# A change to a kernel

A Trainium2 kernel in raw Bass. Each change is traced through the code before it is run; then its result is given, and at the end why.

## The inputs

The reference program's inputs, by name, type and shape:

~~~text
x: float32 [4, 384, 48, 48]
L0_conv_conv_w: float32 [384, 1, 7, 7]
L0_conv_bn_gamma: float32 [384]
L0_conv_bn_beta: float32 [384]
L0_conv_bn_mean: float32 [384]
L0_conv_bn_var: float32 [384]
L0_conv_ln_gamma: float32 [384]
L0_conv_ln_beta: float32 [384]
L0_conv_qkv_w: float32 [1152, 384]
L0_conv_qkv_b: float32 [1152]
L0_conv_proj_w: float32 [384, 384]
L0_conv_proj_b: float32 [384]
L1_conv_dw_w: float32 [384, 1, 7, 7]
L1_conv_dw_b: float32 [384]
L1_conv_ln_g: float32 [384]
L1_conv_ln_b: float32 [384]
L1_conv_w1: float32 [384, 1536]
L1_conv_b1: float32 [1536]
L1_conv_grn_g: float32 [1536]
L1_conv_grn_b: float32 [1536]
L1_conv_w2: float32 [1536, 384]
L1_conv_b2: float32 [384]
~~~

## The kernel

This version passes the check below. Parts that the changes do not touch are left out, as marked.

~~~python
from contextlib import ExitStack
from itertools import product
import numpy as np
import concourse.bass as bass
from concourse import mybir
from concourse.alu_op_type import AluOpType as ALU
F32 = mybir.dt.float32
F32R = mybir.dt.float32r
ACT = mybir.ActivationFunctionType
AX = mybir.AxisListType
B, C, H, W = 4, 384, 48, 48
N = H * W
P = 128
CT = C // P
HEADS, HD = 8, 48
CHUNK = 384
NCH = N // CHUNK
FH = 4 * C
FT = FH // P
PR, PW = 8, 4
PS = PR * PW
PC = P // PS
PG = C // PC
RB, WB = H // PR, W // PW
RUN = RB * WB
TALL = (RB + 1) * WB
TAPS = 6 * PS
KS = 7
LATE = KS // 2
HALF_S = PS // 2
HALF_N = HALF_S * RUN
EARLY_S = LATE * PW
PIECES_0, PIECES_1 = 2, 1
assert HALF_N == 3 * CHUNK and EARLY_S < HALF_S
def f32(ap):
    return ap.bitcast(F32)
def f32r(ap):
    return ap.bitcast(F32R)
def shared_consts(nc, ctx):
    ident = ctx.enter_context(nc.sbuf_tensor("ident", [P, P], F32))
    ones = ctx.enter_context(nc.sbuf_tensor("ones", [P, P], F32))
    made = ctx.enter_context(nc.semaphore("consts_made"))
    with nc.Block() as block:
        @block.gpsimd
        def _(pool):
            pool.memset(ident[:], 0.0).then_inc(made, 1)
            pool.memset(ones[:], 1.0).then_inc(made, 1)
            pool.wait_ge(made, 2)
            pool.affine_select(out=ident[:], in_=ident[:], compare_op=ALU.not_equal, fill=1.0, base=0,
                               pattern=[[-1, P]], channel_multiplier=1).then_inc(made, 1)
    return ident, ones
def half_pieces(n):
    return ((HALF_S, PS, WB),) if n % 2 else ((0, EARLY_S, 0), (EARLY_S, HALF_S, WB))
def at_least(eng, sem, count):
    if not isinstance(count, int) or count > 0:
        eng.wait_ge(sem, count)
class SplitWeights:
    PIECE = 1152
    def __init__(self, nc, held, staged, tag, *sources):
        self.sources = sources
        widths = [w.shape[1] for w in sources]
        self.hi = [held.enter_context(nc.sbuf_tensor(f"{tag}_hi{n}", [P, w], F32R)) for n, w in enumerate(widths)]
        self.lo = [held.enter_context(nc.sbuf_tensor(f"{tag}_lo{n}", [P, w], F32R)) for n, w in enumerate(widths)]
        self.raw = [staged.enter_context(nc.sbuf_tensor(f"{tag}_raw{n}", [P, w], F32)) for n, w in enumerate(widths)]
        self.arrived = held.enter_context(nc.semaphore(f"{tag}_arrived"))
        self.rounded = held.enter_context(nc.semaphore(f"{tag}_rounded"))
        self.ready = held.enter_context(nc.semaphore(f"{tag}_ready"))
# ... lines 68 to 80 left out
def conv_stage(nc, tag, src, taps, affine, dst, beside, nb=B):
    BESIDE_AT = {8 * (i + 1): i for i in range(len(beside.cuts))}
    FETCH_AT = {g - 3: i for g, i in BESIDE_AT.items()}
    assert max(BESIDE_AT) < PG
    with ExitStack() as ctx:
        def sb(name, shape, dt=F32):
            return ctx.enter_context(nc.sbuf_tensor(f"{tag}_{name}", shape, dt))
        def psum(name, shape):
            return ctx.enter_context(nc.psum_tensor(f"{tag}_{name}", shape, F32))
        def sem(name):
            return ctx.enter_context(nc.semaphore(f"{tag}_{name}"))
# ... lines 92 to 119 left out
        def inner(t, k):
            return t[:, k, 1:WB + 1, 1:RB + 1, :]
        def within(g):
            return g < PG
        def uses(g, k):
            return (g - k) // 3
        block = ctx.enter_context(nc.Block())
        @block.sync
        def _(sp):
            def load_x(g):
                k = g % 3
                at_least(sp, x_lo_made, g - 2)
                sp.dma_start(x_raw[:, k].rearrange("p b r w -> p b (r w)"), src_v[g]).then_inc(x_in[k], 16)
            def load_taps(g):
                k = g % 3
                at_least(sp, band_lo_made, g - 2)
                if g < 3:
                    sp.wait_ge(raw_zeroed, g + 1)
                for c in range(PC):
                    rows = slice(c * PS, (c + 1) * PS)
                    sp.dma_start(band_raw[rows, k, c].rearrange("p o s -> p (o s)"), taps[g, rows]).then_inc(tap_in[k], 16)
            load_x(0)
            load_taps(0)
            sp.dma_start(par[:], affine).then_inc(par_in, 16)
            for g in range(1, PG):
                load_taps(g)
                load_x(g)
                if g in FETCH_AT:
                    beside.load(sp, FETCH_AT[g])
            for k in range(3):
                sp.wait_ge(stored[k], PG // 3 * 16)
        @block.scalar
        def _(act):
            def band(g, k):
                act.wait_ge(tap_in[k], (uses(g, k) + 1) * PC * 16)
                at_least(act, conv_done, g - 2)
                act.activation(band_hi[:, k], band_raw[:, k].rearrange("p c o s -> p o c s"), ACT.Copy).then_inc(band_hi_made, 1)
            def finish(g, k):
                act.wait_ge(conv_done, g + 1)
                at_least(act, stored[k], uses(g, k) * 16)
                act.activation(res[:, k].rearrange("p b r w -> p w r b"), acc[:, k, 0:nb * (RB + 1) * WB].rearrange(
                    "p (w r b) -> p w r b", r=RB + 1, b=nb), ACT.Identity,
                               scale=scale[:, bass.ds(g, 1)], bias=shift[:, bass.ds(g, 1)]).then_inc(res_made, 1)
            def store(g, k):
                act.wait_ge(res_made, g + 1)
                act.dma_start(dst_v[g], res[:, k].rearrange("p b r w -> p (b r w)")).then_inc(stored[k], 16)
            def body(g, k):
                if within(g + 1):
                    band(g + 1, (k + 1) % 3)
                if not isinstance(g, int) or g >= 2:
                    store(g - 2, (k + 1) % 3)
                act.wait_ge(x_in[k], uses(g, k) * 16 + 16)
                at_least(act, conv_done, g - 2)
                act.activation(inner(x_hi, k), x_raw[:, k].rearrange("p b r w -> p w r b"), ACT.Copy).then_inc(x_hi_made, 1)
                if g >= 1:
                    finish(g - 1, (k + 2) % 3)
                if g in BESIDE_AT:
                    beside.round(act, BESIDE_AT[g])
            band(0, 0)
            act.wait_ge(par_in, 16)
            act.wait_ge(zeroed, 2)
            if batch_norm:
                act.activation(tmp[:, 0], par[:, 3], ACT.Sqrt, bias=eps_bn[:, 0:1]).then_inc(bn_sd, 1)
            act.wait_ge(bn_dve, steps_bn)
            groups(act, body)
            finish(PG - 1, (PG - 1) % 3)
            for g in (PG - 2, PG - 1):
                store(g, g % 3)
        @block.vector
        def _(dve):
            def band(g, k):
                dve.wait_ge(band_hi_made, g + 1)
                at_least(dve, conv_done, g - 2)
                dve.tensor_tensor(band_lo[:, k], band_raw[:, k].rearrange("p c o s -> p o c s"), f32(band_hi[:, k]), ALU.subtract).then_inc(band_lo_made, 1)
            def body(g, k):
                at_least(dve, conv_done, g - 2)
                dve.wait_ge(x_hi_made, g + 1)
                dve.tensor_tensor(inner(x_lo, k), x_raw[:, k].rearrange("p b r w -> p w r b"), f32(inner(x_hi, k)),
                                  ALU.subtract).then_inc(x_lo_made, 1)
                if within(g + 1):
                    band(g + 1, (k + 1) % 3)
                if g - 1 in BESIDE_AT:
                    beside.low(dve, BESIDE_AT[g - 1])
            dve.memset(eps_bn[:], 1e-5)
            dve.memset(f32(x_hi[:]), 0.0).then_inc(zeroed, 1)
            dve.memset(f32(x_lo[:]), 0.0).then_inc(zeroed, 1)
            dve.wait_ge(par_in, 16)
            if batch_norm:
                dve.wait_ge(bn_sd, 1)
                dve.reciprocal(tmp[:, 1], tmp[:, 0]).then_inc(bn_dve, 1)
                dve.wait_ge(bn_dve, 1)
                dve.tensor_tensor(scale[:], par[:, 0], tmp[:, 1], ALU.mult).then_inc(bn_dve, 1)
                dve.wait_ge(bn_dve, 2)
                dve.tensor_tensor(tmp[:, 2], par[:, 2], scale[:], ALU.mult).then_inc(bn_dve, 1)
                dve.wait_ge(bn_dve, 3)
                dve.tensor_tensor(shift[:], par[:, 1], tmp[:, 2], ALU.subtract).then_inc(bn_dve, 1)
            else:
                dve.memset(scale[:], 1.0).then_inc(bn_dve, 1)
                dve.tensor_copy(shift[:], par[:, 0]).then_inc(bn_dve, 1)
            dve.wait_ge(zeroed, 2)
            band(0, 0)
            groups(dve, body)
        @block.gpsimd
        def _(pool):
            for k in range(3):
                pool.memset(band_raw[:, k], 0.0).then_inc(raw_zeroed, 1)
                pool.wait_ge(raw_zeroed, k + 1)
        @block.tensor
        def _(pe):
            def body(g, k):
                pe.wait_ge(band_hi_made, g + 1)
                pe.wait_ge(x_lo_made, g + 1)
                at_least(pe, res_made, g - 2)
                for j, (mat, x) in enumerate(((band_hi, x_hi), (band_hi, x_lo), (band_lo, x_hi))):
                    if j == 2:
                        pe.wait_ge(band_lo_made, g + 1)
                    for o in range(2):
                        for e in range(3):
                            last = pe.matmul(acc[:, k, 0:nb * (RB + 1) * WB],
                                             mat[:, k, (1 - o) * 3 + 2 - e].rearrange("p c s -> p (c s)"),
                                             x[:, k, e:e + WB, o:o + RB + 1, :].rearrange("p w r b -> p w (r b)"),
                                             start=j == 0 and o == 0 and e == 0, stop=j == 2 and o == 1 and e == 2)
                last.then_inc(conv_done, 1)
            groups(pe, body)
def qkv_stage(nc, ident, x, local, ln_g, ln_b, w, qb, kb, q_outs, k_outs, v_out, nb=B):
    S = nb * NCH
    NT = CHUNK // P
    OUTS = NT + 2 * CT
    with ExitStack() as ctx:
        def sb(name, shape, dt=F32):
            return ctx.enter_context(nc.sbuf_tensor(f"n_{name}", shape, dt))
        def psum(name, shape):
            return ctx.enter_context(nc.psum_tensor(f"n_{name}", shape, F32))
        def sem(name):
            return ctx.enter_context(nc.semaphore(f"n_{name}"))
# ... lines 255 to 286 left out
        def by_chunk(t):
            return t.rearrange("b (t p) n -> b p t n", p=P)
        xs = by_chunk(x)
        v_v = v_out.rearrange("b (s t p) n -> b s p t n", t=NT, p=P)
        L_PARTS = (PIECES_0 * CT * 16, PIECES_1 * CT * 16)
# ... lines 292 to 299 left out
        def now(it):
            return not isinstance(it, int) or it < S
        def earlier(it, d):
            return not isinstance(it, int) or d <= it < S + d
        @block.sync
        def _(sp):
            def cols(t, s):
                return t[s // NCH, :, :, (s % NCH) * CHUNK:(s % NCH + 1) * CHUNK]
            def local_half(n):
                k = n % 2
                at_least(sp, to_tok, (n - 1) * 6 * NT)
                for first, last, at in half_pieces(n):
                    for t in range(CT):
                        sp.dma_start(lc[:, k, t, (first - k * HALF_S) * RUN:(last - k * HALF_S) * RUN].rearrange(
                            "p (s n) -> p s n", n=RUN), local[t * P:(t + 1) * P, first:last, n // 2, at:at + RUN]).then_inc(l_in[k], 16)
            sp.dma_start(xc[:, 0], cols(xs, 0)).then_inc(x_in, 16)
            local_half(0)
            sp.dma_start(gam[:], ln_g.rearrange("(t p) -> p t", p=P), allow_slow_non_contiguous=True).then_inc(par_in, 16)
            sp.dma_start(bet[:], ln_b.rearrange("(t p) -> p t", p=P), allow_slow_non_contiguous=True).then_inc(par_in, 16)
            for i, src in ((0, qb), (1, kb)):
                sp.dma_start(qk_bias[:, i], src.rearrange("(t p) -> p t", p=P), allow_slow_non_contiguous=True).then_inc(par_in, 16)
            for it in range(S + 3):
                if 1 <= it < S:
                    at_least(sp, x_in, it * 16)
                    at_least(sp, to_tok, (2 * it - 3) * NT)
                    sp.dma_start(xc[:, it % 2], cols(xs, it)).then_inc(x_in, 16)
                if it % 3 == 1 and it // 3 + 1 < 2 * nb:
                    local_half(it // 3 + 1)
                if it >= 3:
                    s = it - 3
                    at_least(sp, v_stored, s * 16)
                    sp.wait_ge(out_taken, s * OUTS + NT)
                    sp.dma_start(v_v[s // NCH, s % NCH], v[:, s % 2].rearrange("p t h two d -> p t (h two d)")).then_inc(v_stored, 16)
                    at_least(sp, k_stored, s * 32)
                    sp.wait_ge(out_taken, s * OUTS + NT + CT)
                    for part, out in ((k_hi, k_outs[0]), (k_lo, k_outs[1])):
                        sp.dma_start(cols(by_chunk(out), s), f32(part[:, s % 2])).then_inc(k_stored, 16)
                    at_least(sp, q_stored, s * 32)
                    sp.wait_ge(q_lo_made, (s + 1) * CT)
                    for part, out in ((q_hi, q_outs[0]), (q_lo, q_outs[1])):
                        sp.dma_start(cols(by_chunk(out), s), f32(part[:, s % 2])).then_inc(q_stored, 16)
            sp.wait_ge(v_stored, S * 16)
            sp.wait_ge(k_stored, S * 32)
            sp.wait_ge(q_stored, S * 32)
# ... lines 344 to 376 left out
            def body(it, j):
                k, s = j % 2, it - 2
                begins, ends = now(it), earlier(it, 2)
                if begins:
                    statistics(it * 2)
                if ends:
                    v_low(s, j, 0)
                if begins:
                    inverse(it * 2)
                    normal(0, j, 0)
                if ends:
                    v_low(s, j, 1)
                if begins:
                    normal(0, j, 1)
                    normal(0, j, 2)
                if ends:
                    v_low(s, j, 2)
                if begins:
                    statistics(it * 2 + 1)
                if ends:
                    k_low(s, j, 0)
                if begins:
                    inverse(it * 2 + 1)
                    normal(1, j, 0)
                if ends:
                    k_low(s, j, 1)
                if begins:
                    normal(1, j, 1)
                    normal(1, j, 2)
                if ends:
                    k_low(s, j, 2)
                    at_least(dve, q_lo_made, (s - 1) * CT)
                    for t in range(CT):
                        dve.wait_ge(l_full_made, s * CT + t + 1)
                        dve.wait_ge(out_done, s * OUTS + NT + CT + t + 1)
                        dve.scalar_tensor_tensor(out=q_full[:, k, t], in0=slot(j, NT + CT + t), scalar=qk_bias[:, 0, t:t + 1],
                                                 in1=l_full[:, k, t], op0=ALU.add, op1=ALU.add).then_inc(out_taken, 1)
# ... lines 414 to 439 left out
            def body(it, j):
                s, n = it - 2, it - 1
                k, m = j % 2, (j + 1) % 2
                begins, turns, ends = now(it), earlier(it, 1), earlier(it, 2)
                if ends:
                    v_high(s, j, 0)
                if begins:
                    deviation(it * 2)
                if ends:
                    v_high(s, j, 1)
                    v_high(s, j, 2)
                if turns:
                    at_least(act, lo_made, (n - 1) * CT)
                    at_least(act, out_done, (n - 1) * OUTS)
                    for t in range(CT):
                        affine(full[:, m, t], n * 2, t).then_inc(full_made, 1)
                        if t < CT - 1:
                            high(n, m, t)
                if ends:
                    k_high(s, j, 0)
                if turns:
                    high(n, m, CT - 1)
                if begins:
                    deviation(it * 2 + 1)
                if it == 0:
                    act.wait_ge(par_in, 64)
                if ends:
                    k_high(s, j, 1)
                    k_high(s, j, 2)
                if turns:
                    at_least(act, out_taken, (n - 1) * OUTS)
                    for t in range(CT):
                        affine(l_full[:, m, t], n * 2 + 1, t).then_inc(l_full_made, 1)
                if ends:
                    at_least(act, q_stored, (s - 1) * 32)
                    for t in range(CT):
                        act.wait_ge(out_taken, s * OUTS + NT + CT + t + 1)
                        act.activation(q_hi[:, k, t], q_full[:, k, t], ACT.Copy).then_inc(q_hi_made, 1)
            chunks(act, body)
        @block.gpsimd
        def _(pool):
            def body(it, j):
                s, n = it - 2, it - 1
                k, m = j % 2, (j + 1) % 2
                if earlier(it, 1):
                    at_least(pool, out_done, (n - 1) * OUTS)
                    for t in range(CT):
                        pool.wait_ge(hi_made, n * CT + t + 1)
                        pool.tensor_tensor(lo[:, m, t], full[:, m, t], f32(hi[:, m, t]), ALU.subtract).then_inc(lo_made, 1)
                if earlier(it, 2):
                    at_least(pool, q_stored, (s - 1) * 32)
                    for t in range(CT):
                        pool.wait_ge(q_hi_made, s * CT + t + 1)
                        pool.tensor_tensor(q_lo[:, k, t], q_full[:, k, t], f32(q_hi[:, k, t]), ALU.subtract).then_inc(q_lo_made, 1)
            chunks(pool, body)
        @block.tensor
        def _(pe):
            def tokens(u, src, first):
                at_least(pe, normed, u * NT)
                for t in range(NT):
                    for c in range(CT):
                        at = first + t * P
                        last = pe.transpose(ps_tok[:, t, c * P:(c + 1) * P], src[:, c, at:at + P], ident[:])
                    last.then_inc(to_tok, 1)
            def channels(u, which, k):
                pe.wait_ge(normed, u * NT + NT)
                for c in range(CT):
                    for t in range(NT):
                        last = pe.transpose(ps_ch[:, c, t * P:(t + 1) * P], nrm[:, which, k, t, c * P:(c + 1) * P], ident[:])
                    last.then_inc(to_ch, 1)
            def outs(s, j, those):
                k = j % 2
                for n in those:
                    at_least(pe, out_taken, s * OUTS + n - 1)
                    into = ps_out[:, (j * OUTS + n) % 2, 0:C]
                    if n < NT:
                        tok = slice(n * P, (n + 1) * P)
                        for i, (xp, wp) in enumerate(((hi, wv_hi), (lo, wv_hi), (hi, wv_lo))):
                            for c in range(CT):
                                last = pe.matmul(into, xp[:, k, c, tok], wp[:, c, :],
                                                 start=i == 0 and c == 0, stop=i == 2 and c == CT - 1)
                    else:
                        first = (n - NT - CT) * P if n >= NT + CT else C + (n - NT) * P
                        for i, (wp, xp) in enumerate(((wqk_hi, hi), (wqk_hi, lo), (wqk_lo, hi))):
                            for c in range(CT):
                                last = pe.matmul(into, wp[:, c, first:first + P], xp[:, k, c],
                                                 start=i == 0 and c == 0, stop=i == 2 and c == CT - 1)
                    last.then_inc(out_done, 1)
            def body(it, j):
                s, n = it - 2, it - 1
                if now(it):
                    pe.wait_ge(x_in, it * 16 + 16)
                    tokens(it * 2, xc[:, j % 2], 0)
                if earlier(it, 2):
                    if it == 2:
                        pe.wait_ge(w.ready, len(w.cuts))
                    pe.wait_ge(hi_made, s * CT + CT)
                    pe.wait_ge(lo_made, s * CT + CT)
                    outs(s, j, range(NT))
                if earlier(it, 1):
                    at_least(pe, l_full_made, n * CT)
                    channels(n * 2, 0, (j + 1) % 2)
                if now(it):
                    half = j // 3
                    pe.wait_ge(l_in[half], (it // NCH + 1) * L_PARTS[half])
                    tokens(it * 2 + 1, lc[:, half], j % 3 * CHUNK)
                if earlier(it, 2):
                    outs(s, j, range(NT, NT + CT))
                if earlier(it, 1):
                    pe.wait_ge(full_made, n * CT + CT)
                    channels(n * 2 + 1, 1, (j + 1) % 2)
                if earlier(it, 2):
                    outs(s, j, range(NT + CT, OUTS))
            chunks(pe, body)
def attend_stage(nc, ident, q_in, k_in, v_in, out, nb=B):
    NHEAD = nb * HEADS
    KT = N // P
    PAIRS = KT // 2
    STEPS = NCH * PAIRS
    LAG = 4
    SLOTS = 6
    QT = N // P
    HQ = QT // 2
    UNITS = QT * (NCH // 2)
    assert UNITS == STEPS and (2 * STEPS) % SLOTS == 0
    ROW = 2 * HD
    KB = 64
    MROW = KB + HD
    MAX_FROM = 12
    FOLD_0_AT = MAX_FROM + UNITS // 2 + 1
    FOLD_1_AT = MAX_FROM + 1
    TURN_LAG = 4
    MADE = 5
    AHEAD = STEPS - MAX_FROM
    HALF = STEPS // 2
    COMB_AT = {PAIRS * c + PAIRS - 1 + LAG + 2: c for c in range(NCH)}
    LO_DVE = [n for n in range(STEPS) if n % 2 == 1]
    ON_DVE = {n: i for i, n in enumerate(LO_DVE)}
    ON_POOL = {n: i for i, n in enumerate(n for n in range(STEPS) if n not in ON_DVE)}
    with ExitStack() as ctx:
        def sb(name, shape, dt=F32):
            return ctx.enter_context(nc.sbuf_tensor(f"a_{name}", shape, dt))
        def psum(name, shape):
            return ctx.enter_context(nc.psum_tensor(f"a_{name}", shape, F32))
        def sem(name):
            return ctx.enter_context(nc.semaphore(f"a_{name}"))
        q = sb("q", [P, 2, N], F32R)
        k_hi = sb("k_hi", [P, 2, N], F32R)
        k_lo = sb("k_lo", [P, 2, N], F32R)
        v = sb("v", [P, 2, KT, ROW + 2], F32R)
        e_full = sb("e_full", [P, SLOTS, 2, CHUNK])
        e_hi = sb("e_hi", [P, SLOTS, 2, CHUNK], F32R)
        e_lo = sb("e_lo", [P, SLOTS, 2, CHUNK], F32R)
        o_t = sb("o_t", [ROW + 1, 2, CHUNK])
        r_sum = sb("r_sum", [P, 2, 3])
        o_tok = sb("o_tok", [P, 2, 3, HD])
        mx_part = sb("mx_part", [P, 2, QT, NCH])
        mx = sb("mx", [P, 2, QT])
        mx_row = sb("mx_row", [HQ, 2, P])
        comb = sb("comb", [ROW + 1, HD + 1])
        ps_s = psum("ps_s", [P, 2, 2, 512])
        ps_o = psum("ps_o", [P, 512])
        ps_m = psum("ps_m", [P, 2, 512])
        ps_x = psum("ps_x", [P, 512])
        q_k_hi_in, k_lo_in, v_in_sem = sem("q_k_hi_in"), sem("k_lo_in"), sem("v_arrived")
        made_pool, made_dve, made_k_lo, made_q = sem("made_pool"), sem("made_dve"), sem("made_k_lo"), sem("made_q")
        mx_done = [sem("mx_done_even"), sem("mx_done_odd")]
        mx_red = [sem("mx_red_even"), sem("mx_red_odd")]
        mx_fin = sem("mx_fin")
        row_turned, row_out, row_in = sem("row_turned"), sem("row_out"), [sem("row_in0"), sem("row_in1")]
        s_done, e_made = sem("s_done"), sem("e_made")
        e_hi_made, lo_dve, lo_pool = sem("e_hi_made"), sem("lo_dve"), sem("lo_pool")
        o_done, o_out, comb_done, r_made, o_made, stored = (sem("o_done"), sem("o_out"), sem("comb_done"),
                                                            sem("r_made"), sem("o_made"), sem("stored"))
        def by_head(t):
            return t.rearrange("b (h d) n -> b h d n", d=HD)
        qh_v, ql_v, kh_v, kl_v = (by_head(t) for t in (*q_in, *k_in))
        v_v = v_in.rearrange("b (t p) (h n) -> b h p t n", p=P, h=HEADS)
        out_v = out.rearrange("b (c t p) (h d) -> b h c p t d", p=P, t=3, d=HD)
        def wait_lo(eng, h, n):
            if n in ON_POOL:
                at_least(eng, lo_pool, h * len(ON_POOL) + ON_POOL[n] + 1)
            else:
                at_least(eng, lo_dve, h * len(ON_DVE) + ON_DVE[n] + 1)
        def slot(par, n):
            return (par * STEPS + n) % SLOTS
        def back(h, n, d):
            return (h, n - d) if n >= d else (h - 1, n - d + STEPS)
        def bodies(body, eng):
            body(-1, 1, main=False, prev=False, nxt=True)
            body(0, 0, main=True, prev=False, nxt=True)
            for h in range(1, NHEAD - 1):
                body(h, h % 2, main=True, prev=True, nxt=True)
            body(NHEAD - 1, 1, main=True, prev=True, nxt=False)
            body(NHEAD, 0, main=False, prev=True, nxt=False)
        def max_bank(h, u):
            if isinstance(h, int) and h == 0 and u < AHEAD and u % 3:
                return ps_s[:, u % 3 - 1, :, 0:CHUNK]
            return ps_m[:, :, 0:CHUNK]
        def max_unit(h, par, n, main, nxt):
            if n >= MAX_FROM and nxt:
                return h + 1, 1 - par, n - MAX_FROM
            if n < MAX_FROM and main:
                return h, par, n + STEPS - MAX_FROM
            return None
        block = ctx.enter_context(nc.Block())
        @block.sync
        def _(sp):
            def load(g):
                b, h = g // HEADS, g % HEADS
                sp.wait_ge(q_k_hi_in, g * 64)
                at_least(sp, s_done, (g - 1) * STEPS)
                if g == 1:
                    sp.wait_ge(made_dve, MADE)
                    sp.wait_ge(made_q, 2)
                for first_row, src in ((0, qh_v), (KB, ql_v)):
                    sp.dma_start(f32(k_hi[first_row:first_row + HD, g % 2]), kh_v[b, h]).then_inc(q_k_hi_in, 16)
                    sp.dma_start(f32(q[first_row:first_row + HD, g % 2]), src[b, h]).then_inc(q_k_hi_in, 16)
                sp.wait_ge(k_lo_in, g * 32)
                if g == 1:
                    sp.wait_ge(made_k_lo, 4)
                for first_row in (0, KB):
                    sp.dma_start(f32(k_lo[first_row:first_row + HD, g % 2]), kl_v[b, h]).then_inc(k_lo_in, 16)
                sp.wait_ge(v_in_sem, g * 16)
                at_least(sp, o_done, (g - 1) * STEPS)
                sp.dma_start(f32(v[:, g % 2, :, 0:ROW]), v_v[b, h]).then_inc(v_in_sem, 16)
            sp.wait_ge(made_dve, 2)
            sp.dma_start(f32(k_hi[0:HD, 0]), kh_v[0, 0]).then_inc(q_k_hi_in, 16)
            sp.wait_ge(made_q, 1)
            sp.dma_start(f32(q[0:HD, 0]), qh_v[0, 0]).then_inc(q_k_hi_in, 16)
            sp.wait_ge(made_k_lo, 2)
            sp.wait_ge(q_k_hi_in, 64)
            sp.dma_start(f32(k_lo[0:HD, 0]), kl_v[0, 0]).then_inc(k_lo_in, 16)
            sp.dma_start(f32(v[:, 0, :, 0:ROW]), v_v[0, 0]).then_inc(v_in_sem, 16)
            def row(h, half):
                sp.wait_ge(row_out, h * 2 + half + 1)
                sp.dma_start(f32(q[MROW:MROW + 1, h % 2, half * (N // 2):(half + 1) * (N // 2)]).rearrange(
                    "o (t p) -> o t p", p=P), mx_row[:, half]).then_inc(row_in[half], 16)
            def store(h, c):
                sp.wait_ge(o_made, h * NCH + c + 1)
                at_least(sp, stored, (h * NCH + c) * 16)
                sp.dma_start(out_v[h // HEADS, h % HEADS, c], o_tok[:, c % 2]).then_inc(stored, 16)
            row(0, 0)
            for h in range(NHEAD):
                if h + 1 < NHEAD:
                    load(h + 1)
                if h:
                    store(h - 1, NCH - 1)
                row(h, 1)
                for c in range(NCH - 1):
                    if c == 3 and h + 1 < NHEAD:
                        row(h + 1, 0)
                    store(h, c)
            store(NHEAD - 1, NCH - 1)
            sp.wait_ge(stored, NHEAD * NCH * 16)
        @block.gpsimd
        def _(pool):
            for g in range(2):
                pool.memset(f32(q[32:64, g]), 0.0).then_inc(made_q, 1)
                pool.memset(f32(k_lo[32:64, g]), 0.0).then_inc(made_k_lo, 1)
                pool.memset(f32(k_lo[96:128, g]), 0.0).then_inc(made_k_lo, 1)
                pool.wait_ge(made_k_lo, g * 2 + 2)
            pool.memset(comb[:], 0.0).then_inc(made_pool, 1)
            pool.wait_ge(made_pool, 1)
            pool.affine_select(out=comb[:, 0:HD], in_=comb[:, 0:HD], compare_op=ALU.not_equal, fill=1.0, base=0,
                               pattern=[[-1, HD]], channel_multiplier=1).then_inc(made_pool, 1)
            pool.wait_ge(made_pool, 2)
            pool.affine_select(out=comb[:], in_=comb[:], compare_op=ALU.not_equal, fill=1.0, base=-HD,
                               pattern=[[-1, HD + 1]], channel_multiplier=1).then_inc(made_pool, 1)
            def body(h, par, main, prev, nxt):
                for n in range(STEPS):
                    if main and n in ON_POOL:
                        pool.wait_ge(e_hi_made, h * STEPS + n + 1)
                        at_least(pool, o_done, h * STEPS + n - SLOTS + 1)
                        e = slot(par, n)
                        pool.tensor_tensor(e_lo[:, e], e_full[:, e], f32(e_hi[:, e]), ALU.subtract).then_inc(lo_pool, 1)
            bodies(body, pool)
        @block.scalar
        def _(act):
            def hi_of(h, par, n):
                act.wait_ge(e_made, h * STEPS + n + 1)
                at_least(act, o_done, h * STEPS + n - SLOTS + 1)
                act.activation(e_hi[:, slot(par, n)], e_full[:, slot(par, n)], ACT.Copy).then_inc(e_hi_made, 1)
            def take_out(h, c):
                act.wait_ge(o_done, h * STEPS + PAIRS * (c + 1))
                at_least(act, comb_done, h * NCH + c - 1)
                act.activation(o_t[:, c % 2], ps_o[0:ROW + 1, 0:CHUNK], ACT.Copy).then_inc(o_out, 1)
            def row_of_maxima(h, par, half):
                act.wait_ge(row_turned, h * 2 + half + 1)
                at_least(act, row_in[half], h * 16)
                act.activation(f32r(mx_row[:, half]), ps_x[0:HQ, 0:P], ACT.Copy, scale=-1.0).then_inc(row_out, 1)
            act.wait_ge(made_dve, 2)
            act.dma_start(f32(k_hi[KB:KB + HD, 0]), kh_v[0, 0]).then_inc(q_k_hi_in, 16)
            act.dma_start(f32(q[KB:KB + HD, 0]), ql_v[0, 0]).then_inc(q_k_hi_in, 16)
            act.wait_ge(made_k_lo, 2)
            act.wait_ge(q_k_hi_in, 64)
            act.dma_start(f32(k_lo[KB:KB + HD, 0]), kl_v[0, 0]).then_inc(k_lo_in, 16)
            def body(h, par, main, prev, nxt):
                for n in range(STEPS):
                    c, r = divmod(n - LAG - 1, PAIRS)
                    if main and n >= LAG + PAIRS and r == PAIRS - 1:
                        take_out(h, c)
                    if prev and n == LAG:
                        take_out(h - 1, NCH - 1)
                    if main:
                        act.wait_ge(s_done, h * STEPS + n + 1)
                        p_h, p_n = back(h, n, SLOTS)
                        if prev or n >= SLOTS:
                            wait_lo(act, p_h, p_n)
                        act.activation(e_full[:, slot(par, n)], ps_s[:, n % 2, :, 0:CHUNK], ACT.Exp,
                                       scale=float(HD) ** -0.5).then_inc(e_made, 1)
                        if n >= 1:
                            hi_of(h, par, n - 1)
                    if n == 0 and prev:
                        hi_of(h - 1, 1 - par, STEPS - 1)
                    if nxt and n == FOLD_0_AT + TURN_LAG:
                        row_of_maxima(h + 1, 1 - par, 0)
                    if main and n == FOLD_1_AT + TURN_LAG:
                        row_of_maxima(h, par, 1)
            bodies(body, act)
        @block.vector
        def _(dve):
            for g in range(2):
                dve.memset(f32(k_hi[32:64, g]), 1.0).then_inc(made_dve, 1)
                dve.memset(f32(k_hi[96:128, g]), 1.0).then_inc(made_dve, 1)
            dve.memset(f32(v[:, :, :, ROW:ROW + 1]), 1.0).then_inc(made_dve, 1)
            def lo_of(h, par, n):
                dve.wait_ge(e_hi_made, h * STEPS + n + 1)
                at_least(dve, o_done, h * STEPS + n - SLOTS + 1)
                e = slot(par, n)
                dve.tensor_tensor(e_lo[:, e], e_full[:, e], f32(e_hi[:, e]), ALU.subtract).then_inc(lo_dve, 1)
            def maxima(h, par, u):
                t, pair = divmod(u, NCH // 2)
                if u == 0:
                    at_least(dve, mx_fin, (h - 1) * 2)
                dve.wait_ge(mx_done[u % 2], h * HALF + u // 2 + 1)
                dve.tensor_reduce(mx_part[:, par, t, 2 * pair:2 * pair + 2], max_bank(h, u), AX.X,
                                  ALU.max).then_inc(mx_red[u % 2], 1)
            def fold(h, par, half):
                tiles = slice(half * HQ, (half + 1) * HQ)
                for odd in range(2):
                    dve.wait_ge(mx_red[odd], h * HALF + ((half + 1) * HALF + 1 - odd) // 2)
                at_least(dve, row_turned, (h - 1) * 2)
                dve.tensor_reduce(mx[:, par, tiles], mx_part[:, par, tiles], AX.X, ALU.max).then_inc(mx_fin, 1)
            def normalise(h, c):
                dve.wait_ge(comb_done, h * NCH + c + 1)
                at_least(dve, o_made, h * NCH + c - 1)
                sums = ps_x[:, 0:3 * (HD + 1)].rearrange("p (t d) -> p t d", d=HD + 1)
                dve.reciprocal(r_sum[:, c % 2, :].unsqueeze(2), sums[:, :, HD:HD + 1]).then_inc(r_made, 1)
                dve.wait_ge(r_made, h * NCH + c + 1)
                at_least(dve, stored, (h * NCH + c - 1) * 16)
                dve.tensor_tensor(o_tok[:, c % 2], sums[:, :, 0:HD],
                                  r_sum[:, c % 2, :].unsqueeze(2).to_broadcast([P, 3, HD]), ALU.mult).then_inc(o_made, 1)
            def body(h, par, main, prev, nxt):
                for n in range(STEPS):
                    unit = max_unit(h, par, n, main, nxt)
                    if unit is not None:
                        maxima(*unit)
                    if prev and n < 2 and n - 2 + STEPS in ON_DVE:
                        lo_of(h - 1, 1 - par, n - 2 + STEPS)
                    if main and n >= 2 and n - 2 in ON_DVE:
                        lo_of(h, par, n - 2)
                    if main and n in COMB_AT:
                        normalise(h, COMB_AT[n])
                    if prev and n + STEPS in COMB_AT:
                        normalise(h - 1, COMB_AT[n + STEPS])
                    if nxt and n == FOLD_0_AT:
                        fold(h + 1, 1 - par, 0)
                    if main and n == FOLD_1_AT:
                        fold(h, par, 1)
            bodies(body, dve)
        @block.tensor
        def _(pe):
            pe.wait_ge(made_pool, 3)
            pe.wait_ge(made_dve, 2)
            pe.wait_ge(made_q, 1)
            pe.wait_ge(made_k_lo, 4)
            free = [None]
            def take_ps_x(sem_, count):
                if free[0] is not None:
                    at_least(pe, *free[0])
                free[0] = (sem_, count)
            def maxima(h, par, u):
                t, pair = divmod(u, NCH // 2)
                if u == 0:
                    pe.wait_ge(q_k_hi_in, (h + 1) * 64)
                held = u - 3 if isinstance(h, int) and h == 0 and u < AHEAD else u - 1
                at_least(pe, mx_red[held % 2], h * HALF + held // 2 + 1)
                bank = max_bank(h, u)
                for half in range(2):
                    k0 = (2 * pair + half) * CHUNK
                    last = pe.matmul(bank[:, half], q[0:MROW, par, t * P:(t + 1) * P],
                                     k_hi[0:MROW, par, k0:k0 + CHUNK], start=True, stop=True)
                last.then_inc(mx_done[u % 2], 1)
            def scores(h, par, n):
                c, r = divmod(n, PAIRS)
                cols = slice(c * CHUNK, (c + 1) * CHUNK)
                if n == 0:
                    pe.wait_ge(k_lo_in, (h + 1) * 32)
                if n in (0, HALF):
                    pe.wait_ge(row_in[n // HALF], (h + 1) * 16)
                at_least(pe, e_made, h * STEPS + n - 1)
                if isinstance(h, int) and h == 0 and n < 2:
                    for odd in range(2):
                        pe.wait_ge(mx_red[odd], AHEAD // 2)
                for t in range(2):
                    keys = slice((2 * r + t) * P, (2 * r + t + 1) * P)
                    for part in (k_hi, k_lo):
                        last = pe.matmul(ps_s[:, n % 2, t, 0:CHUNK], part[0:MROW + 1, par, keys], q[0:MROW + 1, par, cols],
                                         start=part is k_hi, stop=part is k_lo)
                last.then_inc(s_done, 1)
            def products(h, par, n):
                c, r = divmod(n, PAIRS)
                if n == 0:
                    pe.wait_ge(v_in_sem, (h + 1) * 16)
                if r == 0:
                    at_least(pe, o_out, h * NCH + c)
                pe.wait_ge(e_hi_made, h * STEPS + n + 1)
                wait_lo(pe, h, n)
                for j, part in enumerate((e_hi, e_lo)):
                    for t in range(2):
                        last = pe.matmul(ps_o[0:ROW + 1, 0:CHUNK], v[:, par, 2 * r + t, 0:ROW + 1], part[:, slot(par, n), t],
                                         start=r == 0 and j == 0 and t == 0, stop=r == PAIRS - 1 and j == 1 and t == 1)
                last.then_inc(o_done, 1)
            def combine(h, c):
                take_ps_x(o_made, h * NCH + c + 1)
                pe.wait_ge(o_out, h * NCH + c + 1)
                for t in range(3):
                    last = pe.matmul(ps_x[:, t * (HD + 1):(t + 1) * (HD + 1)], o_t[:, c % 2, t * P:(t + 1) * P],
                                     comb[:], start=True, stop=True)
                last.then_inc(comb_done, 1)
            def turn(h, par, half):
                take_ps_x(row_out, h * 2 + half + 1)
                pe.wait_ge(mx_fin, h * 2 + half + 1)
                pe.transpose(ps_x[0:HQ, 0:P], mx[:, par, half * HQ:(half + 1) * HQ], ident[:]).then_inc(row_turned, 1)
            def body(h, par, main, prev, nxt):
                if prev:
                    free[0] = (o_made, (h - 1) * NCH + NCH - 1)
                for n in range(STEPS):
                    if main:
                        scores(h, par, n)
                    unit = max_unit(h, par, n, main, nxt)
                    if unit is not None:
                        maxima(*unit)
                    if main and n in COMB_AT:
                        combine(h, COMB_AT[n])
                    if prev and n + STEPS in COMB_AT:
                        combine(h - 1, COMB_AT[n + STEPS])
                    if nxt and n == FOLD_0_AT + TURN_LAG:
                        turn(h + 1, 1 - par, 0)
                    if main and n == FOLD_1_AT + TURN_LAG:
                        turn(h, par, 1)
                    if prev and n < LAG:
                        products(h - 1, 1 - par, n - LAG + STEPS)
                    if main and n >= LAG:
                        products(h, par, n - LAG)
            bodies(body, pe)
def project_stage(nc, ident, o, w, v_bias, p_bias, x, y, nb=B):
    S = nb * NCH
    T3 = CHUNK // P
    with ExitStack() as ctx:
        def sb(name, shape, dt=F32):
            return ctx.enter_context(nc.sbuf_tensor(f"p_{name}", shape, dt))
        def psum(name, shape):
            return ctx.enter_context(nc.psum_tensor(f"p_{name}", shape, F32))
        def sem(name):
            return ctx.enter_context(nc.semaphore(f"p_{name}"))
        w_hi, w_lo = (part[2][:].rearrange("p (t n) -> p t n", t=CT) for part in (w.hi, w.lo))
        vb = sb("vb", [P, CT])
        pb = sb("pb", [P, CT])
        o_tok = sb("o_tok", [P, 2, T3, C])
        res = sb("res", [P, 3, CT, CHUNK])
        o_hi = sb("o_hi", [P, 2, CT, CHUNK], F32R)
        o_lo = sb("o_lo", [P, 2, CT, CHUNK], F32R)
        yt = sb("yt", [P, 2, CT, CHUNK])
        ps_t = psum("ps_t", [P, CT, 512])
        ps_y = psum("ps_y", [P, CT, 512])
        par_in, o_in, res_in, turned = sem("par_in"), sem("o_in"), sem("res_in"), sem("turned")
        hi_made, lo_made, y_done, y_made, stored = (sem("hi_made"), sem("lo_made"), sem("y_done"), sem("y_made"),
                                                    sem("stored"))
        o_v = o.rearrange("b (s t p) c -> (b s) p t c", t=T3, p=P)
        x_v = x.rearrange("b (t p) n -> b p t n", p=P)
        y_v = y.rearrange("b (t p) n -> b p t n", p=P)
        block = ctx.enter_context(nc.Block())
        @block.sync
        def _(sp):
            sp.dma_start(vb[:], v_bias.rearrange("(t p) -> p t", p=P), allow_slow_non_contiguous=True).then_inc(par_in, 16)
            sp.dma_start(pb[:], p_bias.rearrange("(t p) -> p t", p=P), allow_slow_non_contiguous=True).then_inc(par_in, 16)
            for it in range(S + 2):
                if it < S:
                    at_least(sp, o_in, it * 16)
                    at_least(sp, turned, (it - 1) * CT)
                    sp.dma_start(o_tok[:, it % 2], o_v[it]).then_inc(o_in, 16)
                    at_least(sp, res_in, it * 16)
                    at_least(sp, y_made, (it - 2) * CT)
                    sp.dma_start(res[:, it % 3], x_v[it // NCH, :, :, (it % NCH) * CHUNK:(it % NCH + 1) * CHUNK]).then_inc(res_in, 16)
                if it >= 2:
                    s = it - 2
                    at_least(sp, stored, s * 16)
                    sp.wait_ge(y_made, s * CT + CT)
                    sp.dma_start(y_v[s // NCH, :, :, (s % NCH) * CHUNK:(s % NCH + 1) * CHUNK], yt[:, s % 2]).then_inc(stored, 16)
            sp.wait_ge(stored, S * 16)
        @block.scalar
        def _(act):
            act.wait_ge(par_in, 32)
            for it in range(S):
                at_least(act, y_done, (it - 1) * CT)
                for t in range(CT):
                    act.wait_ge(turned, it * CT + t + 1)
                    act.activation(o_hi[:, it % 2, t], ps_t[:, t, 0:CHUNK], ACT.Identity,
                                   bias=vb[:, t:t + 1]).then_inc(hi_made, 1)
        @block.vector
        def _(dve):
            dve.wait_ge(par_in, 32)
            for it in range(S + 1):
                if it < S:
                    for t in range(CT):
                        dve.wait_ge(hi_made, it * CT + t + 1)
                        dve.scalar_tensor_tensor(out=o_lo[:, it % 2, t], in0=ps_t[:, t, 0:CHUNK], scalar=vb[:, t:t + 1],
                                                 in1=f32(o_hi[:, it % 2, t]), op0=ALU.add,
                                                 op1=ALU.subtract).then_inc(lo_made, 1)
                if it >= 1:
                    s = it - 1
                    at_least(dve, stored, (s - 1) * 16)
                    dve.wait_ge(res_in, (s + 1) * 16)
                    for t in range(CT):
                        dve.wait_ge(y_done, s * CT + t + 1)
                        dve.scalar_tensor_tensor(out=yt[:, s % 2, t], in0=ps_y[:, t, 0:CHUNK], scalar=pb[:, t:t + 1],
                                                 in1=res[:, s % 3, t], op0=ALU.add, op1=ALU.add).then_inc(y_made, 1)
        @block.tensor
        def _(pe):
            pe.wait_ge(w.ready, len(w.cuts))
            def turn(s, k):
                pe.wait_ge(o_in, (s + 1) * 16)
                at_least(pe, lo_made, s * CT)
                for c in range(CT):
                    for t in range(T3):
                        last = pe.transpose(ps_t[:, c, t * P:(t + 1) * P], o_tok[:, k, t, c * P:(c + 1) * P], ident[:])
                    last.then_inc(turned, 1)
            def mul(s, k):
                pe.wait_ge(lo_made, (s + 1) * CT)
                for m in range(CT):
                    at_least(pe, y_made, (s - 1) * CT + m + 1)
                    for j, (wp, op) in enumerate(((w_hi, o_hi), (w_hi, o_lo), (w_lo, o_hi))):
                        for c in range(CT):
                            last = pe.matmul(ps_y[:, m, 0:CHUNK], wp[:, c, m * P:(m + 1) * P], op[:, k, c],
                                             start=j == 0 and c == 0, stop=j == 2 and c == CT - 1)
                    last.then_inc(y_done, 1)
            turn(0, 0)
            for it in range(1, S):
                turn(it, it % 2)
                mul(it - 1, (it - 1) % 2)
            mul(S - 1, (S - 1) % 2)
def mlp_stage(nc, ident, ones, src, ln_g, ln_b, w, b1, grn_g, grn_b, b2, y, out, nb=B):
    with ExitStack() as ctx:
        def sb(name, shape, dt=F32):
            return ctx.enter_context(nc.sbuf_tensor(f"m_{name}", shape, dt))
        def psum(name, shape):
            return ctx.enter_context(nc.psum_tensor(f"m_{name}", shape, F32))
        def sem(name):
            return ctx.enter_context(nc.semaphore(f"m_{name}"))
        NF = NCH * FT
        NC3 = NCH * CT
        w1_hi, w1_lo = (part[0][:].rearrange("p (t n) -> p t n", t=CT) for part in (w.hi, w.lo))
        w2_hi, w2_lo = (part[1][:].rearrange("p (t n) -> p t n", t=FT) for part in (w.hi, w.lo))
        hid = sb("hid", [P, FT, N])
        io = sb("io", [P, CT, CHUNK])
        full = sb("full", [P, CT, CHUNK])
        x_hi, x_lo = sb("x_hi", [P, CT, CHUNK], F32R), sb("x_lo", [P, CT, CHUNK], F32R)
        h_hi, h_lo = sb("h_hi", [P, 2, CHUNK], F32R), sb("h_lo", [P, 2, CHUNK], F32R)
        junk = sb("junk", [P, CHUNK])
        par = sb("par", [P, 3, FT])
        bias2, gam, bet = sb("bias2", [P, CT]), sb("gam", [P, CT]), sb("bet", [P, CT])
        sq = sb("sq", [P, FT, NCH])
        tot, gx, nx, gn, scale = (sb(n, [P, FT]) for n in ("tot", "gx", "nx", "gn", "scale"))
        mean = sb("mean", [P, 3])
        NT = CHUNK // P
        st, mv, sd, rstd, eps = sb("st", [P, NT, 6]), sb("mv", [P, NT, 2]), sb("sd", [P, NT]), sb("rstd", [P, NT]), sb("eps", [P, 1])
        ps_h, ps_y, ps_ln = psum("ps_h", [P, 3, 512]), psum("ps_y", [P, CT, 512]), psum("ps_ln", [P, 2, 512])
        ps_sum = ps_ln[:, 1, 0:FT]
        par_in, raw_in, res_in = sem("par_in"), sem("raw_in"), sem("res_in")
        to_tok, stats, sd_made, rs_made, normed, to_ch, full_made, eps_made = (sem(n) for n in (
            "to_tok", "stats", "sd_made", "rs_made", "normed", "to_ch", "full_made", "eps_made"))
        x_free, x_hi_made, x_mid_made, x_lo_made = sem("x_free"), sem("x_hi_made"), sem("x_mid_made"), sem("x_lo_made")
        h_done, h_made, sq_made = sem("h_done"), sem("h_made"), sem("sq_made")
        tot_made, gx_made, gsum_done, grn_step = sem("tot_made"), sem("gx_made"), sem("gsum_done"), sem("grn_step")
        scaled, h_hi_made, h_lo_made = sem("scaled"), sem("h_hi_made"), sem("h_lo_made")
        h_used, y_done, y_made, stored = sem("h_used"), sem("y_done"), sem("y_made"), sem("stored")
        USES = FT - 1
        TOK_AT, SD_AT, NORMAL_AT = 2, 2, 3
        CH_AT = {7: 0, 8: 1, 9: 2}
        X_AT = {2: 0, 3: 1, 4: 2}
        NEXT_LN, NEXT_X = 3, 4
        NEXT_STATS, NEXT_SD, NEXT_NORMAL = {2: 0, 3: 1, 4: 2}, 5, {6: 0, 7: 1, 8: 2}
        NEXT_CH = {9: 0, 10: 1, 11: 2}
        def slot_used(eng, b, n):
            c, f = divmod(n - 2, FT)
            if n < 2:
                at_least(eng, y_done, b * NC3)
            elif f == FT - 1:
                eng.wait_ge(y_done, (b * NCH + c + 1) * CT)
            else:
                eng.wait_ge(h_used, (b * NCH + c) * USES + f + 1)
        GRN = 6
        def pieces(c):
            found, at = [], c * CHUNK
            while at < (c + 1) * CHUNK:
                s, r = divmod(at, RUN)
                shift = 0 if s < EARLY_S else WB
                if r or (s + 1) * RUN > (c + 1) * CHUNK:
                    upto = min((s + 1) * RUN, (c + 1) * CHUNK)
                    found.append((at - c * CHUNK, s, s + 1, shift + r, shift + r + upto - at))
                else:
                    last = min((c + 1) * CHUNK // RUN, EARLY_S if s < EARLY_S else PS)
                    upto = last * RUN
# ... lines 1055 to 1057 left out
        PIECES = [len(pieces(c)) * CT * 16 for c in range(NCH)]
# ... lines 1059 to 1063 left out
        def raw_of(u):
            return io if u % NCH > 1 else early_raw[u % NCH]
# ... lines 1066 to 1072 left out
        def _(sp):
            def raw(u):
                b, c = divmod(u, NCH)
                if c:
                    sp.wait_ge(to_tok, u * 3)
                if c == 2:
                    at_least(sp, stored, b * NCH * 16)
                for at, s0, s1, n0, n1 in pieces(c):
                    for t in range(CT):
                        sp.dma_start(raw_of(u)[:, t, at:at + (s1 - s0) * (n1 - n0)].rearrange("p (s n) -> p s n", n=n1 - n0),
                                     src[t * P:(t + 1) * P, s0:s1, b, n0:n1]).then_inc(raw_in, 16)
            def results(b):
                for c in range(NCH):
                    if c == 0:
                        sp.wait_ge(to_tok, (b + 1) * NC3)
                    at_least(sp, stored, (b * NCH + c) * 16)
                    sp.dma_start(io[:], y_v[b, c]).then_inc(res_in, 16)
                    sp.wait_ge(y_made, b * NC3 + (c + 1) * CT)
                    sp.dma_start(out_v[b, c], io[:]).then_inc(stored, 16)
                    if c == 1 and b + 1 < nb:
                        sp.wait_ge(h_lo_made, b * NF + 2 * FT)
                        raw((b + 1) * NCH)
                    if c == NEXT_X and b + 1 < nb:
                        raw((b + 1) * NCH + 1)
            raw(0)
            for part, v in ((gam, ln_g), (bet, ln_b), (bias2, b2)):
                sp.dma_start(part[:], v.rearrange("(t p) -> p t", p=P), allow_slow_non_contiguous=True).then_inc(par_in, 16)
            for i, v in enumerate((b1, grn_g, grn_b)):
                sp.dma_start(par[:, i], v.rearrange("(t p) -> p t", p=P), allow_slow_non_contiguous=True).then_inc(par_in, 16)
            raw(1)
            for b in range(nb):
                for c in range(2, NCH):
                    raw(b * NCH + c)
                results(b)
            sp.wait_ge(stored, nb * NCH * 16)
# ... lines 1108 to 1356 left out
def build(nc, a, out):
    def scratch(name, shape):
        return nc.dram_tensor(name, shape, F32, kind="Internal").ap()
# ... lines 1360 to 1377 left out
def kernel(**inputs):
# ... lines 1379 to 1383 left out
    def by_group(table):
        return np.broadcast_to(table.reshape(-1, PG, PC).transpose(2, 0, 1)[:, None], (PC, PS, table.shape[0], PG)).reshape(P, -1, PG)
# ... lines 1386 to 1415 left out
    aps = {k: nc.dram_tensor("in_" + k, v.shape, F32, kind="ExternalInput").ap() for k, v in arrays.items()}
    out = nc.dram_tensor("out", (B, C, N), F32, kind="ExternalOutput").ap()
# ... lines 1418 to 1421 left out
~~~

## The check

Each version is built for the chip and then run in the instruction-level simulator with its race detector on. The run must end, and the outputs must be finite and agree with the reference within bounds. A version can fail by a data race, a semaphore race, a deadlock, NaN or inf, wrong values, a read of memory that it has not written, or a refusal by the build. The simulator fills memory that was never written with NaN and refuses most reads of bytes that still belong to an earlier tile.

## Change 1, to the kernel above

~~~diff
--- before.py
+++ after.py
@@ -694,11 +694,13 @@
             sp.wait_ge(stored, NHEAD * NCH * 16)
         @block.gpsimd
         def _(pool):
-            for g in range(2):
+            def pad(g):
                 pool.memset(f32(q[32:64, g]), 0.0).then_inc(made_q, 1)
                 pool.memset(f32(k_lo[32:64, g]), 0.0).then_inc(made_k_lo, 1)
                 pool.memset(f32(k_lo[96:128, g]), 0.0).then_inc(made_k_lo, 1)
+                pool.wait_ge(made_q, g + 1)
                 pool.wait_ge(made_k_lo, g * 2 + 2)
+            pad(0)
             pool.memset(comb[:], 0.0).then_inc(made_pool, 1)
             pool.wait_ge(made_pool, 1)
             pool.affine_select(out=comb[:, 0:HD], in_=comb[:, 0:HD], compare_op=ALU.not_equal, fill=1.0, base=0,
@@ -706,6 +708,8 @@
             pool.wait_ge(made_pool, 2)
             pool.affine_select(out=comb[:], in_=comb[:], compare_op=ALU.not_equal, fill=1.0, base=-HD,
                                pattern=[[-1, HD + 1]], channel_multiplier=1).then_inc(made_pool, 1)
+            pool.wait_ge(made_pool, 3)
+            pad(1)
             def body(h, par, main, prev, nxt):
                 for n in range(STEPS):
                     if main and n in ON_POOL:
@@ -813,7 +817,7 @@
             pe.wait_ge(made_pool, 3)
             pe.wait_ge(made_dve, 2)
             pe.wait_ge(made_q, 1)
-            pe.wait_ge(made_k_lo, 4)
+            pe.wait_ge(made_k_lo, 2)
             free = [None]
             def take_ps_x(sem_, count):
                 if free[0] is not None:
@@ -851,6 +855,7 @@
             def products(h, par, n):
                 c, r = divmod(n, PAIRS)
                 if n == 0:
+                    pe.wait_ge(made_dve, MADE)
                     pe.wait_ge(v_in_sem, (h + 1) * 16)
                 if r == 0:
                     at_least(pe, o_out, h * NCH + c)
~~~

### Trace

1. Hunks, in order.
 - Pool pads: `for g in range(2)` becomes `def pad(g)`, with the same three memsets (`q[32:64, g]`, `k_lo[32:64, g]`, `k_lo[96:128, g]`), a new `pool.wait_ge(made_q, g + 1)` and then the old `made_k_lo` wait. `pad(0)` is called before `comb`.
 - After the second `affine_select`: `pool.wait_ge(made_pool, 3)`, then `pad(1)`.
 - PE preamble: the `made_k_lo` wait drops from 4 to 2.
 - `products`: at `n == 0`, a new `pe.wait_ge(made_dve, MADE)` with `MADE = 5`.
 - No buffer, shape or bank changes.

2. Pool counts by hand.
 - `pad(0)`: `made_q` 0→1, `made_k_lo` 0→2, and the waits ask for 1 and 2.
 - `comb`: `made_pool` 1, 2, 3 with waits 1, 2, and now 3.
 - `pad(1)`: `made_q` 2, `made_k_lo` 4, and the waits ask for 2 and 4.
 - Every wait on this queue is fed by earlier instructions of the same queue, and none depends on another engine. The Pool preamble therefore always ends, and `body` follows it.

3. Can PE's `made_k_lo >= 2` be met by the wrong increments? Increments 3 and 4 are issued only after `pool.wait_ge(made_k_lo, g * 2 + 2)` has passed with g = 0. Value 2 thus means exactly the two slot-0 memsets. SP and ACT already use the same threshold, `wait_ge(made_k_lo, 2)`, for their slot-0 loads. The count is unambiguous.

4. What does PE read of slot 0, and who wrote it?
 - `maxima(0)` reads `q[0:112, 0]` and `k_hi[0:112, 0]`. Rows 48–63 are pads; PE holds `made_q` 1 and `made_dve` 2, and `q_k_hi_in` 64 covers the loaded rows.
 - `scores(0)` also reads `k_lo[0:113, 0]`. Rows 48–63 and 112 are pads under `made_k_lo` 2; rows 0–47 and 64–111 arrive under `k_lo_in` 32.
 - The loads overlapping pads at rows 32–47 and 96–111 wait for `made_k_lo` 2 first, so the zeros cannot overwrite data.
 - Slot 0 is fully written and ordered.

5. Does PE reach slot 1 before `pad(1)` now that the wait for 4 is gone? The first slot-1 use is `maxima(1, ...)`, in body(0) from n = 12, and its u = 0 waits `q_k_hi_in >= 128`. Those 64 extra counts come from `load(1)`, issued after `sp.wait_ge(made_dve, MADE)` and `sp.wait_ge(made_q, 2)`. The q pad and the `k_hi` ones therefore precede it. The Trainium skill's DMA page says only the full semaphore increment means that the data landed, and 128 is the full count, because `load(1)` waits for 64 before adding its four times 16.

6. `k_lo` slot 1: `scores(1, ..., 0)` waits `k_lo_in >= 64`. The two DMAs giving 32→64 are issued after `sp.wait_ge(made_k_lo, 4)`. So the zeros in rows 48–63 and row 112 of slot 1 are ordered before PE through SP. Rows 64–111 are loaded over the pad only after the pad is done, and row 112 keeps its zero. The removed PE wait was redundant for slot 1.

7. Can `pad(1)`, now later, clash with slot-0 work in flight? It writes `q[32:64, 1]`, `k_lo[32:64, 1]` and `k_lo[96:128, 1]`; PE, SP and ACT at that time touch index 0 of the second dimension, which is disjoint free bytes. The maxima-row DMA into slot 1, `row(1, 0)`, goes to partition 112 of q, outside 32–63, and SP issues it after `load(1)`. No shared byte is left unordered.

8. The GpSimd page warns that consecutive Pool instructions do not order its cores. `comb`'s steps already have waits between them, and `pad(1)` writes other tensors. The new waits for `made_q` and `made_pool` 3 only tighten the queue.

9. Could `made_dve >= 5` stall PE? DVE issues two memsets for each of two slots plus the v column: 5, all before any wait. For h = 0 the wait orders the ones column `v[:, :, :, ROW:ROW+1]` ahead of the first product; for later heads it holds at once. The v loads write columns 0 to ROW−1 only, so the ones persist.

10. Does delaying `pad(1)` form a cycle? SP's `load(1)` stands after `row(0, 0)`, which needs ACT's `row_out`, then PE's turn, then DVE's fold. Those need only slot-0 data and `made_pool` 3, which precedes `pad(1)`. Pool needs none of them to run `pad(1)`. No cycle forms.

11. Weighing: operands and engines are unchanged, and some lines of other stages are left out but untouched. The riskiest access is PE's slot-1 `k_lo` read in `scores(1)`, closed by `if g == 1: sp.wait_ge(made_k_lo, 4)` ahead of the DMA that raises `k_lo_in` to 64. A pass is forecast.

Verdict before the run: it passes the check (chance of passing: 95 in 100).

### Result

The version passed the check.

## Why change 1 passed

A near version failed with a data race:

~~~text
RaceCondition: Serialization hazard (Pool instruction with Q7 core 2 writing SBUF partitions 32-47 then Pool instruction with Q7 core 0 writing SBUF partitions 32-47): the earlier instruction is Pool instruction #162 and engine Pool is only synchronized with Pool instructions through #161 when the current instruction issues; two Q7 cores both reading, or both writing, the same 16 SBUF partitions at the same time can corrupt data and hang the Pool engine (seen on trn2 hardware). Make the Pool engine wait for the earlier instruction's completion before it issues the current one.
Earlier instruction:
[cut]
~~~

From that version to this one:

~~~diff
--- before.py
+++ after.py
@@ -709,4 +709,5 @@
             pool.affine_select(out=comb[:], in_=comb[:], compare_op=ALU.not_equal, fill=1.0, base=-HD,
                                pattern=[[-1, HD + 1]], channel_multiplier=1).then_inc(made_pool, 1)
+            pool.wait_ge(made_pool, 3)
             pad(1)
             def body(h, par, main, prev, nxt):
~~~

The risk is inside the Pool queue, where `pad(1)` now directly follows the second `affine_select` on `comb`. That instruction writes `comb[:]`, which starts at partition 0 and has `ROW + 1` = 97 rows, so core 2 writes partitions 32–47. The first memset of `pad(1)` writes `q[32:64, 1]`. Cores are counted from the operand's start partition, so core 0 writes partitions 32–47.

The message states the rule: two Q7 cores must not both write the same 16 partitions at the same time. That the bytes belong to different tensors does not help. The GpSimd page says consecutive Pool instructions are no barrier between the cores.

`pool.wait_ge(made_pool, 3)` separates the two, because the third `made_pool` increment is that `affine_select`'s completion. The near version differs by this line alone, and its message has core 2 and then core 0 on partitions 32–47. It names the earlier instruction only as #162. The earlier writes of `comb` are covered by waits, so #162 is the last `affine_select`; the first instruction after it with core 0 on partitions 32–47 is the `q` memset.

In the kernel before the change both pads preceded `comb`. After the last `affine_select` came `body`, whose `e_hi_made` wait lies behind PE's `pe.wait_ge(made_pool, 3)`.

After `pad(0)`, its waits order the memsets ahead of `comb`. PE's reads of slot 1 and the DMA writes into it are ordered as traced.

On a chip. No chip run of this version is shown, and a pass in the simulator leaves that open.

The trace in hindsight. The pass was reached without its deciding reason. Steps 4 to 6 and 9 soundly close the PE and DMA side. Step 8 met the right place and closed it wrongly.

Step 8 is false at "The new waits for `made_q` and `made_pool` 3 only tighten the queue". Without the wait for `made_pool` 3 the near version fails with a race. Its premise, "`pad(1)` writes other tensors", is true but does not close the hazard: core 2 and core 0 both write partitions 32–47.

Step 11 accordingly names the PE read of `k_lo` as the riskiest access; the near run points to the Pool pair.

Whether the new `made_q` waits are needed is not run. No step rests on left-out lines.

To carry over. When a Pool instruction is moved behind another whose operand starts at a different partition, map both to Q7 cores from their start partitions, and check for a completion wait between them if different cores write the same 16 partitions, even in different tensors.
